# A change to a kernel

A Trainium2 kernel in raw Bass. Each change is traced through the code before it is run; then its result is given, and at the end why.

## The inputs

From the reference program:

~~~python
kernel_name = 'mk_dlrm_tower_d1_rec_r8_b34b01'
~~~

The reference program's inputs, by name, type and shape:

~~~text
r_dense_t: float32 [2048, 256]
ids: int32 [2048, 26]
tbl_0: float32 [1000, 64]
tbl_1: float32 [1000, 64]
tbl_2: float32 [1000, 64]
tbl_3: float32 [125000, 64]
tbl_4: float32 [12500, 64]
tbl_5: float32 [12500, 64]
tbl_6: float32 [12500, 64]
tbl_7: float32 [1000, 64]
tbl_8: float32 [12500, 64]
tbl_9: float32 [12500, 64]
tbl_10: float32 [1000, 64]
tbl_11: float32 [125000, 64]
tbl_12: float32 [125000, 64]
tbl_13: float32 [12500, 64]
tbl_14: float32 [12500, 64]
tbl_15: float32 [1000, 64]
tbl_16: float32 [1250, 64]
tbl_17: float32 [12500, 64]
tbl_18: float32 [1000, 64]
tbl_19: float32 [1000, 64]
tbl_20: float32 [1250, 64]
tbl_21: float32 [1000, 64]
tbl_22: float32 [1000, 64]
tbl_23: float32 [1250, 64]
tbl_24: float32 [1000, 64]
tbl_25: float32 [1250, 64]
W_top1: float32 [768, 512]
b_top1: float32 [512]
W_top2: float32 [512, 256]
b_top2: float32 [256]
W_top3: float32 [256, 1]
L0_rec_Wd: float32 [128, 256]
L0_rec_gd: float32 [128]
L0_rec_bd: float32 [128]
L0_rec_Ws: float32 [128, 64]
L0_rec_gs: float32 [128]
L0_rec_bs: float32 [128]
L0_rec_Wsi: float32 [32, 26]
L0_rec_gsi: float32 [32]
L0_rec_bsi: float32 [32]
L0_rec_Wl: float32 [512, 528]
L0_rec_gl: float32 [512]
L0_rec_bl: float32 [512]
~~~

## The kernel

This version passes the check below. Parts that the changes do not touch are left out, as marked.

~~~python
from contextlib import ExitStack
import numpy as np
import concourse.bass as bass
from concourse import mybir
F32 = mybir.dt.float32
I32 = mybir.dt.int32
ALU = mybir.AluOpType
ACT = mybir.ActivationFunctionType
AX = mybir.AxisListType.X
EPS = 1e-5
VOCAB = [1000, 1000, 1000, 125000, 12500, 12500, 12500, 1000, 12500, 12500, 1000, 125000, 125000,
         12500, 12500, 1000, 1250, 12500, 1000, 1000, 1250, 1000, 1000, 1250, 1000, 1250]
B = 2048
NF = len(VOCAB)
D = 64
E = 128
NP = 32
DD = 256
ML = 512
USED = 384
H1, H2 = 512, 256
SQ = 4
ROWS = SQ * NF
GU = 8
SU = SQ * GU
UB = 4
SB = UB * SU
GB = UB * GU
NB = B // SB
NG = B // SQ
SLOTS = NP + 2
KC = 5
NK = 18
ZROW = NP * SLOTS
PACK = 384
ZPAD = 3 + NP * (SLOTS + 1)
COL_SUM, COL_ONE, COL_ONES = 31, 63, 64
def pair_at(p, k):
    row, slot = divmod(p * SLOTS + 2 + p + k, SLOTS)
    if row >= NP or slot < 2 or slot - 2 == row:
        return None
    return max(row, slot - 2), min(row, slot - 2)
# ... lines 43 to 46 left out
        if pair is None or pair in taken:
# ... lines 48 to 56 left out
def dlrm_kernel(nc, a):
    scratch = nc.dram_tensor("products", (NB, 128, GB, SLOTS), F32, kind="Internal").ap()
    with ExitStack() as ctx:
        def sb(name, shape, dt=F32):
            return ctx.enter_context(nc.sbuf_tensor(name, shape, dt))
        def pb(name):
            return ctx.enter_context(nc.psum_tensor(name, [128, 512], F32))
        def sem(name):
            return ctx.enter_context(nc.semaphore(name))
        eye = sb("eye", [128, 128])
        centre = sb("centre", [128, 128])
        masks = sb("masks", [128, 3, KC, 128])
        row_base = sb("row_base", [ROWS, 1])
        last_one = sb("last_one", [ROWS, D + 1])
        ws = sb("ws", [E, D])
        gs_bs = sb("gs_bs", [E, 2])
        wc = sb("wc", [E, D])
        wc_gs = sb("wc_gs", [E, D + 1])
        wy = sb("wy", [D + 1, E])
        gram = sb("gram", [128, 128])
        wsi = sb("wsi", [ROWS, SQ, NP])
        wsi_sum = sb("wsi_sum", [ROWS, SQ])
        wsi_c = sb("wsi_c", [ROWS, SQ, NP])
        wd = sb("wd", [128, 2, E])
        gd_b = sb("gd_b", [128, E])
# ... lines 82 to 101 left out
        prod = sb("prod", [ROWS, GU, D])
        var_e = sb("var_e", [ROWS, GU])
        var_g = sb("var_g", [ROWS, GU])
        sd_e = sb("sd_e", [ROWS, GU])
        rs_e = sb("rs_e", [ROWS, GU])
        rows_n = sb("rows_n", [ROWS, GU, D])
        ut = sb("ut", [D + 1, GU, SQ * NP])
        y_sq = sb("y_sq", [E, SU, NP])
        y_sum = sb("y_sum", [E, SU])
        y_sd = sb("y_sd", [E, SU])
        y_rs = sb("y_rs", [E, SU])
        feat = sb("feat", [E, UB, SU, SLOTS])
        zs = sb("zs", [128, 2, GU, SLOTS])
# ... lines 115 to 123 left out
        x_full = sb("x_full", [128, E])
# ... lines 125 to 135 left out
        eps_col = sb("eps_col", [128, 1])
        p_t, p_q, p_u, p_z, p_a, p_b = (pb(n) for n in ("p_t", "p_q", "p_u", "p_z", "p_a", "p_b"))
        p_y = ctx.enter_context(nc.psum_tensor("p_y", [128, 1024], F32))
# ... lines 139 to 142 left out
        first_in = sem("first_in")
        x_weights_in = sem("x_weights_in")
# ... lines 145 to 152 left out
        prepared = sem("prepared")
# ... lines 154 to 166 left out
        var_ready = sem("var_ready")
        sd_ready = sem("sd_ready")
        rs_ready = sem("rs_ready")
        rows_ready = sem("rows_ready")
        u_done = sem("u_done")
        ut_ready = sem("ut_ready")
        y_done = sem("y_done")
        sq_ready = sem("sq_ready")
        y_summed = sem("y_summed")
        y_sd_ready = sem("y_sd_ready")
        y_rs_ready = sem("y_rs_ready")
        y_ready = sem("y_ready")
        z_done = sem("z_done")
# ... lines 180 to 183 left out
        dt_ready = sem("dt_ready")
        x_done = sem("x_done")
# ... lines 186 to 188 left out
        x_ready = sem("x_ready")
        xt_done = sem("xt_done")
        xt_ready = sem("xt_ready")
# ... lines 192 to 212 left out
        out_stored = sem("out_stored")
        def after(eng, semaphore, count):
            if not isinstance(count, int) or count > 0:
                eng.wait_ge(semaphore, count)
        def stages(n):
            return n < NB, 1 <= n <= NB, 2 <= n
        def iterations(eng, body, peel=False):
            body(0, 0)
            body(1, 1)
            with eng.Fori(2, NB - 1 if peel else NB) as i:
                body(i, 2)
            if peel:
                body(NB - 1, NB - 1)
            body(NB, NB)
            body(NB + 1, NB + 1)
        def present(n, j):
            units, layer, _ = stages(n)
            return units, (layer if j < 1 else units), (layer if j < 2 else units)
        N_FIRST, N_X, N_TOP = 5, 3, 10
        block = ctx.enter_context(nc.Block())
        @block.sync
        def _(sp):
            sp.dma_start(ids[:], a["ids"].rearrange("(t g s) f -> g t (s f)", g=128, s=SQ)).then_inc(ids_in, 16)
            sp.dma_start(eye[:], a["eye"]).then_inc(eye_in, 16)
            sp.dma_start(row_base[:], a["row_base"]).then_inc(eye_in, 16)
            sp.dma_start(ws[:], a["Ws"]).then_inc(first_in, 16)
            sp.dma_start(centre[:], a["centre"]).then_inc(first_in, 16)
            sp.dma_start(gs_bs[:], a["gs_bs"]).then_inc(first_in, 16)
            sp.dma_start(wsi[:], a["Wsi_blocks"]).then_inc(first_in, 16)
            sp.dma_start(last_one[:], a["last_one"]).then_inc(first_in, 16)
            dense = a["dense"].rearrange("(n g s) d -> n s g d", g=GB, s=SQ)
            def load_dense(i):
                for s in range(SQ):
                    sp.dma_start(dense_x[32 * s:32 * s + 32, :], dense[i, s]).then_inc(dense_x_in, 16)
            def body(i, n):
                units, layer, top = stages(n)
                if n == 0:
                    load_dense(0)
                    sp.dma_start(wd[:], a["WdT"].rearrange("(c p) e -> p c e", p=128)).then_inc(x_weights_in, 16)
                    sp.dma_start(gd_b[:], a["gd_rows"]).then_inc(x_weights_in, 16)
                    sp.dma_start(bd_b[:], a["bd_rows"]).then_inc(x_weights_in, 16)
                    sp.dma_start(w1z[:], a["W1"][0:USED, :].rearrange("(c p) m -> p c m", p=128)).then_inc(top_weights_in, 16)
                    sp.dma_start(gl_bl[:], a["gl_bl"]).then_inc(top_weights_in, 16)
                    sp.dma_start(b1[:], a["b1"]).then_inc(top_weights_in, 16)
                    sp.dma_start(pair_gb[:], a["pair_gb"]).then_inc(top_weights_in, 16)
                    sp.dma_start(masks[:], a["masks"]).then_inc(top_weights_in, 16)
                    sp.dma_start(wl[:], a["Wl_rows"].rearrange("(c p) m -> p c m", p=128)).then_inc(top_weights_in, 16)
                    sp.dma_start(w1[:, 3:5, :], a["W1"][ML:ML + DD, :].rearrange("(c p) m -> p c m", p=128)
                                 ).then_inc(top_weights_in, 16)
                    sp.dma_start(w2[:], a["W2"].rearrange("(c p) m -> p c m", p=128)).then_inc(top_weights_in, 16)
                    sp.dma_start(b2[:], a["b2"]).then_inc(top_weights_in, 16)
                    sp.dma_start(w3[:], a["W3"]).then_inc(top_weights_in, 16)
                for j in range(UB):
                    if j == 2 and n < NB - 1:
                        sp.wait_ge(dt_put, i + 1)
                        load_dense(i + 1)
                    if present(n, j)[2]:
                        of, quarter = (i - 1 if j < 2 else i), (j - 2) % UB
                        sp.wait_ge(zs_ready, UB * i + j - 1)
                        sp.dma_start(scratch[of, :, GU * quarter:GU * quarter + GU, :],
                                     zs[:, j % 2]).then_inc(z_stored[j % 2], 16)
                    if j == 1 and layer:
                        for m in range(2):
                            sp.wait_ge(z_stored[m], 32 * i)
                        sp.sem_inc(read_begun, 1)
                        for s in range(SQ):
                            sp.dma_start(plain[32 * s:32 * s + 32],
                                         scratch[i - 1, 32 * s:32 * s + 32, :, :].rearrange("p g c -> g p c")
                                         ).then_inc(zb_in, 16)
            iterations(sp, body, peel=True)
            sp.wait_ge(out_ready, NB)
            sp.dma_start(a["out"].rearrange("(a b) c -> a (b c)", a=1),
                         y_row[:].rearrange("p n g s -> p (n g s)")).then_inc(out_stored, 16)
            sp.wait_ge(out_stored, 16)
        @block.gpsimd
        def _(pool):
            def body(i):
                for j in range(UB):
                    pool.wait_ge(index_ready, UB * i + j + 1)
                    pool.sem_inc(gather_begun, 1)
                    for g in range(GU):
                        pool.indirect_dma_start(
                            out=rows[:, j, g, :], out_offset=None, in_=a["table"],
                            in_offset=bass.IndirectOffsetOnAxis(ap=index_now[:, j, g:g + 1], axis=0),
                        ).then_inc(gathered[j], 16)
            body(0)
            with pool.Fori(1, NB) as i:
                body(i)
        @block.tensor
        def _(pe):
            pe.wait_ge(eye_in, 32)
            pe.wait_ge(ids_float, 1)
            for t in range(4):
                last = nc.tensor.transpose(p_a[0:ROWS, 128 * t:128 * t + 128], ids_f[:, t, :], eye[:])
            last.then_inc(ids_turned, 1)
            pe.wait_ge(first_in, 16 * N_FIRST)
            nc.tensor.matmul(p_b[:, 0:D], centre[:], ws[:], start=True, stop=True).then_inc(wc_done, 1)
            pe.wait_ge(wc_ready, 2)
            nc.tensor.transpose(p_t[0:D + 1, 0:E], wc_gs[:], eye[:])
            nc.tensor.matmul(p_q[0:D, 0:D], wc[:], wc[:], start=True, stop=True)
            nc.tensor.matmul(p_q[D:2 * D, 0:D], wc[:], wc[:], start=True, stop=True).then_inc(wy_done, 1)
            pe.wait_ge(wsi_ready, 1)
            nc.tensor.matmul(p_u[0:D + 1, 0:SQ * NP], last_one[:], wsi_c[:].rearrange("r s p -> r (s p)"),
                             start=True, stop=True).then_inc(u_const_done, 1)
            pe.wait_ge(units_ready, 1)
            def body(i, n):
                units, layer, top = stages(n)
                for j in range(UB):
                    k = UB * i + j
                    now, lag1, lag2 = present(n, j)
                    if now:
                        pe.wait_ge(gathered[j], 16 * GU * (i + 1))
                        after(pe, et_ready, k)
                        for m in range(GU // 2):
# ... lines 327 to 331 left out
                        after(pe, zt_ready, i - 1)
                        pe.wait_ge(dense_x_in, 64 * (i + 1))
                        for c in range(2):
                            last = nc.tensor.transpose(p_a[:, 128 * c:128 * c + 128],
                                                       dense_x[:, 128 * c:128 * c + 128], eye[:])
                        last.then_inc(dt_put, 1)
                    if lag1:
                        pe.wait_ge(rows_ready, k)
                        after(pe, ut_ready, 2 * (k - 1))
                        for g in range(GU // 2):
                            for h in range(2):
                                last = nc.tensor.matmul(p_u[D * h:D * h + D, 128 * g:128 * g + 128],
                                                        rows_n[:, GU // 2 * h + g, :],
                                                        wsi_c[:].rearrange("r s p -> r (s p)"), start=True, stop=True)
                        last.then_inc(u_done, 1)
# ... lines 347 to 353 left out
                    if j == 0 and top:
                        pe.wait_ge(z_hat_ready, i - 1)
                        for c in range(3):
                            last = nc.tensor.transpose(p_b[:, 128 * c:128 * c + 128],
                                                       z_hat[:, 128 * c:128 * c + 128], eye[:])
                        last.then_inc(hz_done, 1)
                    if j == 2 and units:
                        pe.wait_ge(x_ready, i + 1)
                        nc.tensor.transpose(p_a[:, 128:256], x_full[:], eye[:]).then_inc(xt_done, 1)
                    if j == 3 and top:
                        pe.wait_ge(h2_ready, 2 * (i - 1))
                        for c in range(2):
                            last = nc.tensor.matmul(p_b[0:1, 256:384], w3[:, c:c + 1], h2[:, c, :],
                                                    start=c == 0, stop=c == 1)
                        last.then_inc(out_done, 1)
                    if j == 3 and layer:
# ... lines 370 to 372 left out
                        if units:
                            pe.wait_ge(xt_ready, i + 1)
                        for k4 in range(16):
                            q = k4 % 4
# ... lines 377 to 379 left out
                        pe.wait_ge(sum_put, i)
                        after(pe, out_ready, i - 1)
                        for q, products in enumerate((skew[:, :, 16], skew[:, :, 17], plain[:, :, 1], plain[:, :, 0])):
                            last = nc.tensor.matmul(p_b[32 * q:32 * q + 32, PACK:PACK + 128], products, eye[:],
                                                    start=True, stop=True)
                        last.then_inc(pack_done, 1)
                    if lag1:
                        after(pe, y_ready, k - 1)
                        for h in range(2):
                            pe.wait_ge(ut_ready, 2 * k - 1 + h)
                            last = nc.tensor.matmul(p_y[:, 512 * h:512 * h + 512], wy[:],
                                                    ut[:, 4 * h:4 * h + 4, :].rearrange("d g c -> d (g c)"),
                                                    start=True, stop=True)
                        last.then_inc(y_done, 1)
                    if j == 0 and units:
                        pe.wait_ge(dt_ready, 2 * (i + 1))
                        pe.wait_ge(x_weights_in, 16 * N_X)
                        for c in range(2):
                            last = nc.tensor.matmul(p_a[:, 0:E], dt[:, c, :], wd[:, c, :], start=c == 0, stop=c == 1)
                        last.then_inc(x_done, 1)
                    if lag2:
                        pe.wait_ge(y_ready, k - 1)
                        pe.wait_ge(xt_ready, i if j < 2 else i + 1)
                        after(pe, zs_ready, k - 2)
                        for g in range(GU):
                            for s in range(SQ):
                                f = feat[:, (j - 2) % UB, SQ * g + s, :]
                                last = nc.tensor.matmul(p_z[32 * s:32 * s + 32, SLOTS * g:SLOTS * g + SLOTS],
                                                        f[:, 2:SLOTS], f, start=True, stop=True)
                        last.then_inc(z_done, 1)
                    if n == 0 and j == 2:
                        pe.wait_ge(top_weights_in, 16 * N_TOP)
                        for m in range(4):
                            for c in range(3):
                                last = nc.tensor.matmul(p_b[:, 128 + m:129 + m], w1z[:, c, 128 * m:128 * m + 128],
                                                        gl_bl[:, 1, c:c + 1], start=c == 0, stop=c == 2)
                        last.then_inc(bl_done, 1)
# ... lines 417 to 421 left out
                    if j == 1 and top:
                        pe.wait_ge(dt_ready, 2 * (i - 1))
                        pe.wait_ge(hz_ready, i - 1)
                        for m in range(4):
# ... lines 426 to 447 left out
        def _(act):
            act.wait_ge(units_ready, 1)
            def body(i, n):
                units, layer, top = stages(n)
                for j in range(UB):
                    k = UB * i + j
                    now, lag1, lag2 = present(n, j)
                    if j == 3 and top:
                        act.wait_ge(h2_done, i - 1)
                        after(act, out_done, i - 2)
                        for m in range(2):
                            nc.scalar.activation(h2[:, m, :], p_b[:, 128 * m:128 * m + 128], ACT.Relu,
                                                 bias=b2[:, m:m + 1]).then_inc(h2_ready, 1)
                    if now:
                        act.wait_ge(et_put, k + 1)
                        after(act, q_done, k)
                        nc.scalar.copy(et[:].rearrange("d m r -> d (m r)"), p_t[:, 0:ROWS * GU // 2]).then_inc(et_ready, 1)
                    if j == 0 and top:
                        act.wait_ge(l_var_ready, i - 1)
                        nc.scalar.activation(l_sd[:], l_mv[:, 1:2], ACT.Sqrt, bias=eps_col[:]).then_inc(l_sd_ready, 1)
                    if j == 1 and layer:
                        act.wait_ge(y_summed, k - 1)
                        nc.scalar.activation(y_sd[:], y_sum[:], ACT.Sqrt, bias=eps_col[:], scale=1.0 / NP).then_inc(y_sd_ready, 1)
                    if lag1:
                        act.wait_ge(u_done, k)
                        after(act, y_done, k - 1)
                        for h in range(2):
                            nc.scalar.copy(ut[0:D, GU // 2 * h:GU // 2 * (h + 1), :].rearrange("d g c -> d (g c)"),
                                           p_u[D * h:D * h + D, :]).then_inc(ut_ready, 1)
                    if j == 0 and units:
                        act.wait_ge(dt_put, i + 1)
                        after(act, x_done, i)
                        nc.scalar.copy(dt[:].rearrange("d c b -> d (c b)"), p_a[:, 0:DD]).then_inc(dt_ready, 1)
                        nc.scalar.copy(dt_all[:, i].rearrange("d c b -> d (c b)"), p_a[:, 0:DD]).then_inc(dt_ready, 1)
                    if j == 0 and top:
                        act.wait_ge(hz_done, i - 1)
                        nc.scalar.copy(hz[:].rearrange("d c b -> d (c b)"), p_b[:, 0:USED]).then_inc(hz_ready, 1)
                    if j == 2 and units:
                        act.wait_ge(xt_done, i + 1)
                        after(act, z_done, UB * i)
                        nc.scalar.copy(feat[:].rearrange("e u (g s) c -> e c s (u g)", s=SQ)[:, 0],
                                       p_a[:, 128:256].rearrange("e (s g) -> e s g", s=SQ)).then_inc(xt_ready, 1)
                    if j == 2 and top:
                        act.wait_ge(h1_done, i - 1)
                        after(act, h2_done, i - 2)
                        for m in range(4):
                            nc.scalar.activation(h1[:, m, :], p_b[:, 128 * m:128 * m + 128], ACT.Relu,
                                                 bias=b1z[:, m:m + 1]).then_inc(h1_ready, 1)
                    if j == 3 and top:
                        act.wait_ge(out_done, i - 1)
                        nc.scalar.copy(y_row[:, i - 2, :, :].rearrange("p g s -> p s g"),
                                       p_b[0:1, 256:384].rearrange("p (s g) -> p s g", s=SQ)).then_inc(out_ready, 1)
                    if now:
                        act.wait_ge(var_ready, k + 1)
                        nc.scalar.activation(sd_e[:], var_g[:], ACT.Sqrt).then_inc(sd_ready, 1)
                    if j == 1 and units:
                        act.wait_ge(x_var_ready, i + 1)
                        nc.scalar.activation(x_sd[:], x_mv[:, 1:2], ACT.Sqrt, bias=eps_col[:]).then_inc(x_sd_ready, 1)
                    if j == 3 and layer:
                        act.wait_ge(zt_done, i)
                        after(act, l_done, i - 1)
                        nc.scalar.copy(zt[:, 0:4, :].rearrange("r c b -> r (c b)"), p_a[:]).then_inc(zt_ready, 1)
                    if lag1:
                        act.wait_ge(y_done, k)
                        after(act, y_summed, k - 1)
                        nc.scalar.activation(y_sq[:].rearrange("e b p -> e (b p)"), p_y[:], ACT.Square).then_inc(sq_ready, 1)
                    if lag2:
                        act.wait_ge(z_done, k - 1)
                        after(act, z_stored[j % 2], 16 * (2 * i + (j - 2) // 2))
                        nc.scalar.copy(zs[:, j % 2].rearrange("r g c -> r (g c)"), p_z[:, 0:GU * SLOTS]).then_inc(zs_ready, 1)
                    if lag1 and j > 0:
                        act.wait_ge(y_summed, k)
                        nc.scalar.activation(y_sd[:], y_sum[:], ACT.Sqrt, bias=eps_col[:], scale=1.0 / NP).then_inc(y_sd_ready, 1)
                    if n == 1 and j == 3:
                        act.wait_ge(top_ready, 1)
            iterations(act, body)
        @block.vector
        def _(dve):
            dve.wait_ge(ids_in, 16)
            nc.vector.tensor_copy(ids_f[:], ids[:]).then_inc(ids_float, 1)
            nc.vector.memset(index[:, NG:], 0).then_inc(prepared, 1)
            nc.vector.memset(eps_col[:], EPS).then_inc(prepared, 1)
            nc.vector.memset(gram[:], 0.0).then_inc(prepared, 1)
            dve.wait_ge(ids_turned, 1)
            nc.vector.tensor_scalar(index[:, 0:NG], p_a[0:ROWS, :], row_base[:], None, ALU.add).then_inc(prepared, 1)
            dve.wait_ge(prepared, 4)
            for j in range(UB):
                nc.vector.tensor_copy(index_now[:, j, :], index[:, GU * j:GU * j + GU]).then_inc(index_ready, 1)
            dve.wait_ge(wc_done, 1)
            nc.vector.tensor_copy(wc[:], p_b[:, 0:D]).then_inc(wc_ready, 1)
            nc.vector.tensor_copy(wc_gs[:, D:D + 1], gs_bs[:, 1:2]).then_inc(prepared, 1)
            dve.wait_ge(prepared, 5)
            nc.vector.tensor_scalar(wc_gs[:, 0:D], p_b[:, 0:D], gs_bs[:, 0:1], None, ALU.mult).then_inc(wc_ready, 1)
            nc.vector.tensor_reduce(wsi_sum[:], wsi[:], AX, ALU.add).then_inc(prepared, 1)
            dve.wait_ge(prepared, 6)
            nc.vector.scalar_tensor_tensor(out=wsi_c[:], in0=wsi_sum[:].unsqueeze(2).to_broadcast([ROWS, SQ, NP]),
                                           scalar=-1.0 / NP, in1=wsi[:], op0=ALU.mult, op1=ALU.add).then_inc(wsi_ready, 1)
            nc.vector.memset(feat[:, :, :, 1], 1.0).then_inc(prepared, 1)
            nc.vector.memset(zb[:], 0.0).then_inc(prepared, 1)
            dve.wait_ge(wy_done, 1)
            nc.vector.tensor_copy(wy[:], p_t[0:D + 1, 0:E]).then_inc(prepared, 1)
            for h in range(2):
                nc.vector.tensor_scalar(gram[D * h:D * h + D, D * h:D * h + D], p_q[D * h:D * h + D, 0:D], 1.0 / E,
                                        None, ALU.mult).then_inc(prepared, 1)
            dve.wait_ge(u_const_done, 1)
            nc.vector.tensor_copy(ut[D:D + 1, :, :], p_u[D:D + 1, 0:SQ * NP].unsqueeze(1).to_broadcast([1, GU, SQ * NP])
                                  ).then_inc(prepared, 1)
            dve.wait_ge(prepared, 12)
            nc.vector.sem_inc(units_ready, 1)
            def prepare_layers(part):
                if part == 0:
                    dve.wait_ge(top_weights_in, 16 * N_TOP)
                    for c in range(3):
                        nc.vector.tensor_scalar(w1[:, c, :], w1z[:, c, :], gl_bl[:, 0, c:c + 1], None, ALU.mult
                                                ).then_inc(prepared, 1)
                    for n, (u, v) in enumerate(((0, 1), (0, 3), (1, 2), (2, 3))):
                        nc.vector.tensor_tensor(pair_x[:, n, :], pair_gb[:, u, :], pair_gb[:, v, :], ALU.mult
                                                ).then_inc(prepared, 1)
                elif part == 1:
                    dve.wait_ge(prepared, 19)
                    for c in range(KC):
                        nc.vector.tensor_scalar(fold[:, c, :], masks[:, 0, c, :], pair_x[:, 1, c:c + 1], None, ALU.mult
                                                ).then_inc(prepared, 1)
                    for c in range(KC):
                        nc.vector.tensor_scalar(wk[:, c, :], wl[:, c, :], pair_x[:, 0, c:c + 1], None, ALU.mult
                                                ).then_inc(prepared, 1)
                elif part == 2:
                    for m in (1, 2):
                        dve.wait_ge(prepared, 24 + KC * m)
                        for c in range(KC):
                            nc.vector.scalar_tensor_tensor(
                                out=fold[:, c, :], in0=masks[:, m, c, :], scalar=pair_x[:, m + 1, c:c + 1],
                                in1=fold[:, c, :], op0=ALU.mult, op1=ALU.add).then_inc(prepared, 1)
                    dve.wait_ge(bl_done, 1)
                    nc.vector.tensor_tensor(b1z[:], p_b[:, 128:132], b1[:], ALU.add).then_inc(prepared, 1)
                    nc.vector.memset(skew[:, NP - 1:NP, 17], 1.0).then_inc(prepared, 1)
                    dve.wait_ge(prepared, 41)
                    nc.vector.sem_inc(fold_ready, 1)
                else:
                    dve.wait_ge(fold_done, 1)
                    nc.vector.tensor_tensor(wk[:, KC - 1, :], wk[:, KC - 1, :], p_b[:], ALU.add).then_inc(top_ready, 1)
            def body(i, n):
                units, layer, top = stages(n)
                for j in range(UB):
                    k = UB * i + j
                    now, lag1, _ = present(n, j)
                    if j == 0 and top:
                        dve.wait_ge(l_done, i - 1)
                        nc.vector.bn_stats(l_stat[:], p_b[:]).then_inc(l_stat_ready, 1)
                        dve.wait_ge(top_weights_in, 16 * N_TOP)
                        dve.wait_ge(l_stat_ready, i - 1)
                        nc.vector.bn_aggr(l_mv[:], l_stat[:]).then_inc(l_var_ready, 1)
                        dve.wait_ge(l_sd_ready, i - 1)
                        nc.vector.reciprocal(l_rs[:], l_sd[:]).then_inc(l_rs_ready, 1)
                        dve.wait_ge(l_rs_ready, i - 1)
                        nc.vector.tensor_scalar(z_hat[:], p_b[:, 0:USED], l_mv[:, 0:1], l_rs[:], ALU.subtract, ALU.mult
                                                ).then_inc(z_hat_ready, 1)
                    if now:
                        dve.wait_ge(q_done, k + 1)
                        nc.vector.tensor_tensor(prod[:].rearrange("r g d -> r (g d)"), p_q[0:ROWS, :],
                                                rows[:, j, :, :].rearrange("r g d -> r (g d)"), ALU.mult).then_inc(q_used, 1)
                        dve.wait_ge(q_used, k + 1)
                        nc.vector.tensor_reduce(var_e[:], prod[:], AX, ALU.add).then_inc(var_summed, 1)
                        dve.wait_ge(var_summed, k + 1)
                        nc.vector.tensor_scalar(var_g[:], var_e[:], 0.0, EPS, ALU.max, ALU.add).then_inc(var_ready, 1)
                        dve.wait_ge(sd_ready, k + 1)
                        nc.vector.reciprocal(rs_e[:], sd_e[:]).then_inc(rs_ready, 1)
                        dve.wait_ge(rs_ready, k + 1)
                        after(dve, u_done, k)
                        nc.vector.tensor_tensor(rows_n[:], rows[:, j, :, :], rs_e[:].unsqueeze(2).to_broadcast([ROWS, GU, D]),
                                                ALU.mult).then_inc(rows_ready, 1)
                        nc.vector.tensor_copy(index_now[:, j, :], index[:, bass.ds(GU * (k + UB), GU)]).then_inc(index_ready, 1)
                    if j == 1 and units:
                        dve.wait_ge(x_done, i + 1)
                        nc.vector.bn_stats(x_stat[:], p_a[:, 0:E]).then_inc(x_chain, 1)
                        dve.wait_ge(x_weights_in, 16 * N_X)
                        dve.wait_ge(x_chain, 4 * i + 1)
                        nc.vector.bn_aggr(x_mv[:], x_stat[:]).then_inc(x_var_ready, 1)
# ... lines 626 to 630 left out
                        dve.wait_ge(x_chain, 4 * i + 3)
                        nc.vector.tensor_tensor(x_g[:], x_hat[:], gd_b[:], ALU.mult).then_inc(x_chain, 1)
                        dve.wait_ge(x_chain, 4 * i + 4)
                        nc.vector.tensor_tensor(x_full[:], x_g[:], bd_b[:], ALU.add).then_inc(x_ready, 1)
# ... lines 635 to 655 left out
_TABLES = [f"tbl_{f}" for f in range(NF)]
def kernel(**inputs):
# ... lines 658 to 673 left out
        if q < NP:
            masks[0, n, COL_ONES + p] = 1.0
            masks[1, n, COL_ONES + q] = 1.0
            masks[2, n, COL_ONE] = float(E)
        else:
            masks[1, n, COL_SUM] = 1.0
    last_one = np.zeros((ROWS, D + 1), np.float32)
    last_one[:, D] = 1.0
    base = np.concatenate([[0], np.cumsum(VOCAB)[:-1]]).astype(np.float32)
    def cols(v):
        return v.reshape(-1, 128).T
    arrays = {
        "ids": x["ids"],
        "table": np.concatenate([x[t] for t in _TABLES]),
# ... lines 688 to 700 left out
        "b2": cols(x["b_top2"]),
        "W3": x["W_top3"].reshape(2, 128).T,
        "eye": np.eye(128, dtype=np.float32),
        "centre": (np.eye(E) - 1.0 / E).astype(np.float32),
        "masks": masks.reshape(3, KC, 128, 128).transpose(2, 0, 1, 3),
        "last_one": last_one,
        "row_base": np.tile(base, SQ).reshape(ROWS, 1),
    }
    arrays = {k: np.ascontiguousarray(v) for k, v in arrays.items()}
    nc = _bacc.Bacc("TRN2", target_bir_lowering=False, num_devices=1)
    a = {k: nc.dram_tensor(f"in_{k}", v.shape, mybir.dt.from_np(v.dtype), kind="ExternalInput").ap()
         for k, v in arrays.items()}
    a["out"] = nc.dram_tensor("out_y", (B, 1), F32, kind="ExternalOutput").ap()
# ... lines 714 to 717 left out
~~~

## The check

Each version is built for the chip and then run in the instruction-level simulator with its race detector on. The run must end, and the outputs must be finite and agree with the reference within bounds. A version can fail by a data race, a semaphore race, a deadlock, NaN or inf, wrong values, a read of memory that it has not written, or a refusal by the build. The simulator fills memory that was never written with NaN and refuses most reads of bytes that still belong to an earlier tile. The race detector takes semaphore waits and drains, with what follows from them, as order. Queue order serves between TensorE's matmuls and transposes, except in the row-tile case below; on another engine it does not order a compute instruction's write after an earlier compute instruction's read, whatever the distance. It also counts as data races, when nothing orders them, two engines on one PSUM bank and 32-partition quadrant, reads included; two matmuls from different row tiles of one tiling mode into one bank and quadrant; and two Pool instructions in which different Q7 cores both read or both write the same 16 partitions, the cores being counted from each operand's start partition. A wait on an engine's compute instruction covers its earlier compute instructions. Most reads of SBUF or PSUM bytes last written under another tensor's name are refused, padding included.

## Change 1, to the kernel above

~~~diff
--- before.py
+++ after.py
@@ -3,6 +3,7 @@
 import concourse.bass as bass
 from concourse import mybir
 F32 = mybir.dt.float32
+F32R = mybir.dt.float32r
 I32 = mybir.dt.int32
 ALU = mybir.AluOpType
 ACT = mybir.ActivationFunctionType
@@ -67,12 +68,14 @@
         centre = sb("centre", [128, 128])
         masks = sb("masks", [128, 3, KC, 128])
         row_base = sb("row_base", [ROWS, 1])
-        last_one = sb("last_one", [ROWS, D + 1])
+        last_one = sb("last_one", [ROWS, D + 3])
+        part_rows = sb("part_rows", [D + 3, 4])
         ws = sb("ws", [E, D])
         gs_bs = sb("gs_bs", [E, 2])
         wc = sb("wc", [E, D])
-        wc_gs = sb("wc_gs", [E, D + 1])
-        wy = sb("wy", [D + 1, E])
+        wc_gs = sb("wc_gs", [E, D + 3])
+        wy_high = sb("wy_high", [2 * D, E], F32R)
+        wy_low = sb("wy_low", [D + 3, E], F32R)
         gram = sb("gram", [128, 128])
         wsi = sb("wsi", [ROWS, SQ, NP])
         wsi_sum = sb("wsi_sum", [ROWS, SQ])
@@ -105,7 +108,10 @@
         sd_e = sb("sd_e", [ROWS, GU])
         rs_e = sb("rs_e", [ROWS, GU])
         rows_n = sb("rows_n", [ROWS, GU, D])
-        ut = sb("ut", [D + 1, GU, SQ * NP])
+        ut = sb("ut", [2 * D, GU, SQ * NP], F32R)
+        ut_high = sb("ut_high", [D + 3, GU, SQ * NP], F32R)
+        high = sb("high", [128, 2, 128], F32R)
+        low = sb("low", [128, 2, 128])
         y_sq = sb("y_sq", [E, SU, NP])
         y_sum = sb("y_sum", [E, SU])
         y_sd = sb("y_sd", [E, SU])
@@ -170,6 +176,8 @@
         rows_ready = sem("rows_ready")
         u_done = sem("u_done")
         ut_ready = sem("ut_ready")
+        high_ready = sem("high_ready")
+        low_ready = sem("low_ready")
         y_done = sem("y_done")
         sq_ready = sem("sq_ready")
         y_summed = sem("y_summed")
@@ -228,7 +236,7 @@
         def present(n, j):
             units, layer, _ = stages(n)
             return units, (layer if j < 1 else units), (layer if j < 2 else units)
-        N_FIRST, N_X, N_TOP = 5, 3, 10
+        N_FIRST, N_X, N_TOP = 6, 3, 10
         block = ctx.enter_context(nc.Block())
         @block.sync
         def _(sp):
@@ -240,6 +248,7 @@
             sp.dma_start(gs_bs[:], a["gs_bs"]).then_inc(first_in, 16)
             sp.dma_start(wsi[:], a["Wsi_blocks"]).then_inc(first_in, 16)
             sp.dma_start(last_one[:], a["last_one"]).then_inc(first_in, 16)
+            sp.dma_start(part_rows[:], a["part_rows"]).then_inc(first_in, 16)
             dense = a["dense"].rearrange("(n g s) d -> n s g d", g=GB, s=SQ)
             def load_dense(i):
                 for s in range(SQ):
@@ -308,11 +317,11 @@
             pe.wait_ge(first_in, 16 * N_FIRST)
             nc.tensor.matmul(p_b[:, 0:D], centre[:], ws[:], start=True, stop=True).then_inc(wc_done, 1)
             pe.wait_ge(wc_ready, 2)
-            nc.tensor.transpose(p_t[0:D + 1, 0:E], wc_gs[:], eye[:])
+            nc.tensor.transpose(p_t[0:D + 3, 0:E], wc_gs[:], eye[:])
             nc.tensor.matmul(p_q[0:D, 0:D], wc[:], wc[:], start=True, stop=True)
             nc.tensor.matmul(p_q[D:2 * D, 0:D], wc[:], wc[:], start=True, stop=True).then_inc(wy_done, 1)
             pe.wait_ge(wsi_ready, 1)
-            nc.tensor.matmul(p_u[0:D + 1, 0:SQ * NP], last_one[:], wsi_c[:].rearrange("r s p -> r (s p)"),
+            nc.tensor.matmul(p_u[0:D + 3, 0:SQ * NP], last_one[:], wsi_c[:].rearrange("r s p -> r (s p)"),
                              start=True, stop=True).then_inc(u_const_done, 1)
             pe.wait_ge(units_ready, 1)
             def body(i, n):
@@ -335,9 +344,12 @@
                             last = nc.tensor.transpose(p_a[:, 128 * c:128 * c + 128],
                                                        dense_x[:, 128 * c:128 * c + 128], eye[:])
                         last.then_inc(dt_put, 1)
+                    if j == 2 and units:
+                        pe.wait_ge(x_ready, i + 1)
+                        nc.tensor.transpose(p_a[:, 128:256], x_full[:], eye[:]).then_inc(xt_done, 1)
                     if lag1:
                         pe.wait_ge(rows_ready, k)
-                        after(pe, ut_ready, 2 * (k - 1))
+                        after(pe, low_ready, 2 * (k - 1))
                         for g in range(GU // 2):
                             for h in range(2):
                                 last = nc.tensor.matmul(p_u[D * h:D * h + D, 128 * g:128 * g + 128],
@@ -357,9 +369,6 @@
                             last = nc.tensor.transpose(p_b[:, 128 * c:128 * c + 128],
                                                        z_hat[:, 128 * c:128 * c + 128], eye[:])
                         last.then_inc(hz_done, 1)
-                    if j == 2 and units:
-                        pe.wait_ge(x_ready, i + 1)
-                        nc.tensor.transpose(p_a[:, 128:256], x_full[:], eye[:]).then_inc(xt_done, 1)
                     if j == 3 and top:
                         pe.wait_ge(h2_ready, 2 * (i - 1))
                         for c in range(2):
@@ -383,20 +392,6 @@
                             last = nc.tensor.matmul(p_b[32 * q:32 * q + 32, PACK:PACK + 128], products, eye[:],
                                                     start=True, stop=True)
                         last.then_inc(pack_done, 1)
-                    if lag1:
-                        after(pe, y_ready, k - 1)
-                        for h in range(2):
-                            pe.wait_ge(ut_ready, 2 * k - 1 + h)
-                            last = nc.tensor.matmul(p_y[:, 512 * h:512 * h + 512], wy[:],
-                                                    ut[:, 4 * h:4 * h + 4, :].rearrange("d g c -> d (g c)"),
-                                                    start=True, stop=True)
-                        last.then_inc(y_done, 1)
-                    if j == 0 and units:
-                        pe.wait_ge(dt_ready, 2 * (i + 1))
-                        pe.wait_ge(x_weights_in, 16 * N_X)
-                        for c in range(2):
-                            last = nc.tensor.matmul(p_a[:, 0:E], dt[:, c, :], wd[:, c, :], start=c == 0, stop=c == 1)
-                        last.then_inc(x_done, 1)
                     if lag2:
                         pe.wait_ge(y_ready, k - 1)
                         pe.wait_ge(xt_ready, i if j < 2 else i + 1)
@@ -407,6 +402,25 @@
                                 last = nc.tensor.matmul(p_z[32 * s:32 * s + 32, SLOTS * g:SLOTS * g + SLOTS],
                                                         f[:, 2:SLOTS], f, start=True, stop=True)
                         last.then_inc(z_done, 1)
+                    if lag1:
+                        after(pe, y_ready, k - 1)
+                        for h in range(2):
+                            half = slice(GU // 2 * h, GU // 2 * (h + 1))
+                            pe.wait_ge(low_ready, 2 * k - 1 + h)
+                            nc.tensor.matmul(p_y[:, 512 * h:512 * h + 512], wy_high[:],
+                                             ut[:, half, :].rearrange("d g c -> d (g c)"), start=True, stop=False)
+                            if h == 0:
+                                pe.wait_ge(high_ready, k)
+                            last = nc.tensor.matmul(p_y[:, 512 * h:512 * h + 512], wy_low[:],
+                                                    ut_high[:, half, :].rearrange("d g c -> d (g c)"),
+                                                    start=False, stop=True)
+                        last.then_inc(y_done, 1)
+                    if j == 0 and units:
+                        pe.wait_ge(dt_ready, 2 * (i + 1))
+                        pe.wait_ge(x_weights_in, 16 * N_X)
+                        for c in range(2):
+                            last = nc.tensor.matmul(p_a[:, 0:E], dt[:, c, :], wd[:, c, :], start=c == 0, stop=c == 1)
+                        last.then_inc(x_done, 1)
                     if n == 0 and j == 2:
                         pe.wait_ge(top_weights_in, 16 * N_TOP)
                         for m in range(4):
@@ -462,18 +476,25 @@
                         act.wait_ge(et_put, k + 1)
                         after(act, q_done, k)
                         nc.scalar.copy(et[:].rearrange("d m r -> d (m r)"), p_t[:, 0:ROWS * GU // 2]).then_inc(et_ready, 1)
+                    if j == 2 and units:
+                        act.wait_ge(xt_done, i + 1)
+                        after(act, z_done, UB * i)
+                        nc.scalar.copy(feat[:].rearrange("e u (g s) c -> e c s (u g)", s=SQ)[:, 0],
+                                       p_a[:, 128:256].rearrange("e (s g) -> e s g", s=SQ)).then_inc(xt_ready, 1)
                     if j == 0 and top:
                         act.wait_ge(l_var_ready, i - 1)
                         nc.scalar.activation(l_sd[:], l_mv[:, 1:2], ACT.Sqrt, bias=eps_col[:]).then_inc(l_sd_ready, 1)
-                    if j == 1 and layer:
-                        act.wait_ge(y_summed, k - 1)
-                        nc.scalar.activation(y_sd[:], y_sum[:], ACT.Sqrt, bias=eps_col[:], scale=1.0 / NP).then_inc(y_sd_ready, 1)
                     if lag1:
                         act.wait_ge(u_done, k)
                         after(act, y_done, k - 1)
                         for h in range(2):
                             nc.scalar.copy(ut[0:D, GU // 2 * h:GU // 2 * (h + 1), :].rearrange("d g c -> d (g c)"),
                                            p_u[D * h:D * h + D, :]).then_inc(ut_ready, 1)
+                        act.wait_ge(ut_ready, 2 * k)
+                        nc.scalar.copy(ut_high[0:D], ut[0:D].bitcast(F32)).then_inc(high_ready, 1)
+                    if j == 1 and layer:
+                        act.wait_ge(y_summed, k - 1)
+                        nc.scalar.activation(y_sd[:], y_sum[:], ACT.Sqrt, bias=eps_col[:], scale=1.0 / NP).then_inc(y_sd_ready, 1)
                     if j == 0 and units:
                         act.wait_ge(dt_put, i + 1)
                         after(act, x_done, i)
@@ -482,11 +503,6 @@
                     if j == 0 and top:
                         act.wait_ge(hz_done, i - 1)
                         nc.scalar.copy(hz[:].rearrange("d c b -> d (c b)"), p_b[:, 0:USED]).then_inc(hz_ready, 1)
-                    if j == 2 and units:
-                        act.wait_ge(xt_done, i + 1)
-                        after(act, z_done, UB * i)
-                        nc.scalar.copy(feat[:].rearrange("e u (g s) c -> e c s (u g)", s=SQ)[:, 0],
-                                       p_a[:, 128:256].rearrange("e (s g) -> e s g", s=SQ)).then_inc(xt_ready, 1)
                     if j == 2 and top:
                         act.wait_ge(h1_done, i - 1)
                         after(act, h2_done, i - 2)
@@ -535,7 +551,7 @@
                 nc.vector.tensor_copy(index_now[:, j, :], index[:, GU * j:GU * j + GU]).then_inc(index_ready, 1)
             dve.wait_ge(wc_done, 1)
             nc.vector.tensor_copy(wc[:], p_b[:, 0:D]).then_inc(wc_ready, 1)
-            nc.vector.tensor_copy(wc_gs[:, D:D + 1], gs_bs[:, 1:2]).then_inc(prepared, 1)
+            nc.vector.tensor_copy(wc_gs[:, D:D + 3], gs_bs[:, 1:2].to_broadcast([E, 3])).then_inc(prepared, 1)
             dve.wait_ge(prepared, 5)
             nc.vector.tensor_scalar(wc_gs[:, 0:D], p_b[:, 0:D], gs_bs[:, 0:1], None, ALU.mult).then_inc(wc_ready, 1)
             nc.vector.tensor_reduce(wsi_sum[:], wsi[:], AX, ALU.add).then_inc(prepared, 1)
@@ -545,14 +561,31 @@
             nc.vector.memset(feat[:, :, :, 1], 1.0).then_inc(prepared, 1)
             nc.vector.memset(zb[:], 0.0).then_inc(prepared, 1)
             dve.wait_ge(wy_done, 1)
-            nc.vector.tensor_copy(wy[:], p_t[0:D + 1, 0:E]).then_inc(prepared, 1)
             for h in range(2):
+                nc.vector.tensor_copy(wy_high[D * h:D * h + D, :], p_t[0:D, 0:E]).then_inc(prepared, 1)
                 nc.vector.tensor_scalar(gram[D * h:D * h + D, D * h:D * h + D], p_q[D * h:D * h + D, 0:D], 1.0 / E,
                                         None, ALU.mult).then_inc(prepared, 1)
+            dve.wait_ge(prepared, 12)
+            nc.vector.tensor_tensor(wy_low[0:D, :], p_t[0:D, 0:E], wy_high[0:D, :].bitcast(F32), ALU.subtract
+                                    ).then_inc(prepared, 1)
             dve.wait_ge(u_const_done, 1)
-            nc.vector.tensor_copy(ut[D:D + 1, :, :], p_u[D:D + 1, 0:SQ * NP].unsqueeze(1).to_broadcast([1, GU, SQ * NP])
-                                  ).then_inc(prepared, 1)
-            dve.wait_ge(prepared, 12)
+            for n, (source, rows_out) in enumerate(((p_t[D:D + 3, 0:E], wy_low[D:D + 3, :]),
+                                                    (p_u[D:D + 3, 0:SQ * NP], ut_high[D:D + 3, 0, :]))):
+                nc.vector.tensor_copy(high[D:D + 3, n, :], source).then_inc(prepared, 1)
+                dve.wait_ge(prepared, 14 + 4 * n)
+                nc.vector.tensor_tensor(low[D:D + 3, n, :], source, high[D:D + 3, n, :].bitcast(F32), ALU.subtract
+                                        ).then_inc(prepared, 1)
+                dve.wait_ge(prepared, 15 + 4 * n)
+                nc.vector.tensor_scalar(low[D:D + 3, n, :], low[D:D + 3, n, :], part_rows[D:D + 3, 2 * n + 1:2 * n + 2], None,
+                                        ALU.mult).then_inc(prepared, 1)
+                dve.wait_ge(prepared, 16 + 4 * n)
+                nc.vector.scalar_tensor_tensor(out=rows_out, in0=high[D:D + 3, n, :].bitcast(F32),
+                                               scalar=part_rows[D:D + 3, 2 * n:2 * n + 1], in1=low[D:D + 3, n, :],
+                                               op0=ALU.mult, op1=ALU.add).then_inc(prepared, 1)
+            dve.wait_ge(prepared, 21)
+            nc.vector.tensor_copy(ut_high[D:D + 3, 1:GU, :], ut_high[D:D + 3, 0, :].bitcast(F32).unsqueeze(1)
+                                  .to_broadcast([3, GU - 1, SQ * NP])).then_inc(prepared, 1)
+            dve.wait_ge(prepared, 22)
             nc.vector.sem_inc(units_ready, 1)
             def prepare_layers(part):
                 if part == 0:
@@ -564,7 +597,7 @@
                         nc.vector.tensor_tensor(pair_x[:, n, :], pair_gb[:, u, :], pair_gb[:, v, :], ALU.mult
                                                 ).then_inc(prepared, 1)
                 elif part == 1:
-                    dve.wait_ge(prepared, 19)
+                    dve.wait_ge(prepared, 29)
                     for c in range(KC):
                         nc.vector.tensor_scalar(fold[:, c, :], masks[:, 0, c, :], pair_x[:, 1, c:c + 1], None, ALU.mult
                                                 ).then_inc(prepared, 1)
@@ -573,7 +606,7 @@
                                                 ).then_inc(prepared, 1)
                 elif part == 2:
                     for m in (1, 2):
-                        dve.wait_ge(prepared, 24 + KC * m)
+                        dve.wait_ge(prepared, 34 + KC * m)
                         for c in range(KC):
                             nc.vector.scalar_tensor_tensor(
                                 out=fold[:, c, :], in0=masks[:, m, c, :], scalar=pair_x[:, m + 1, c:c + 1],
@@ -581,7 +614,7 @@
                     dve.wait_ge(bl_done, 1)
                     nc.vector.tensor_tensor(b1z[:], p_b[:, 128:132], b1[:], ALU.add).then_inc(prepared, 1)
                     nc.vector.memset(skew[:, NP - 1:NP, 17], 1.0).then_inc(prepared, 1)
-                    dve.wait_ge(prepared, 41)
+                    dve.wait_ge(prepared, 51)
                     nc.vector.sem_inc(fold_ready, 1)
                 else:
                     dve.wait_ge(fold_done, 1)
@@ -602,6 +635,15 @@
                         dve.wait_ge(l_rs_ready, i - 1)
                         nc.vector.tensor_scalar(z_hat[:], p_b[:, 0:USED], l_mv[:, 0:1], l_rs[:], ALU.subtract, ALU.mult
                                                 ).then_inc(z_hat_ready, 1)
+                    if lag1:
+                        for h in range(2):
+                            half = slice(GU // 2 * h, GU // 2 * (h + 1))
+                            dve.wait_ge(ut_ready, 2 * k - 1 + h)
+                            after(dve, y_done, k - 1)
+                            nc.vector.tensor_tensor(ut[D:2 * D, half, :].rearrange("d g c -> d (g c)"),
+                                                    p_u[D * h:D * h + D, :],
+                                                    ut[0:D, half, :].rearrange("d g c -> d (g c)").bitcast(F32),
+                                                    ALU.subtract).then_inc(low_ready, 1)
                     if now:
                         dve.wait_ge(q_done, k + 1)
                         nc.vector.tensor_tensor(prod[:].rearrange("r g d -> r (g d)"), p_q[0:ROWS, :],
@@ -677,8 +719,10 @@
             masks[2, n, COL_ONE] = float(E)
         else:
             masks[1, n, COL_SUM] = 1.0
-    last_one = np.zeros((ROWS, D + 1), np.float32)
-    last_one[:, D] = 1.0
+    last_one = np.zeros((ROWS, D + 3), np.float32)
+    last_one[:, D:] = 1.0
+    part_rows = np.zeros((D + 3, 4), np.float32)
+    part_rows[D:] = [[1, 0, 1, 0], [1, 0, 0, 1], [0, 1, 1, 0]]
     base = np.concatenate([[0], np.cumsum(VOCAB)[:-1]]).astype(np.float32)
     def cols(v):
         return v.reshape(-1, 128).T
@@ -704,6 +748,7 @@
         "centre": (np.eye(E) - 1.0 / E).astype(np.float32),
         "masks": masks.reshape(3, KC, 128, 128).transpose(2, 0, 1, 3),
         "last_one": last_one,
+        "part_rows": part_rows,
         "row_base": np.tile(base, SQ).reshape(ROWS, 1),
     }
     arrays = {k: np.ascontiguousarray(v) for k, v in arrays.items()}
~~~

### Trace

1. Hunks in order.
- `F32R` is added. `last_one` widens to [104, 67]. `part_rows` [67, 4] is new. `wc_gs` becomes [128, 67]. `wy` becomes `wy_high` [128, 128] and `wy_low` [67, 128], both F32R.
- `ut` becomes [128, 8, 128] F32R. `ut_high` [67, 8, 128], `high` and `low` are new.
- Semaphores `high_ready` and `low_ready` are new. `N_FIRST` goes to 6, with one more DMA on sync.
- PE: the preamble outputs `p_t[0:67]` and `p_u[0:67]` grow. The x_full transpose moves ahead of the u matmuls. The u matmuls wait on `low_ready`. The y and x matmuls move behind the z matmuls. Each y half is now two accumulating matmuls.
- ACT: the xt copy moves up, the deferred `y_sd` moves below the ut copies, and a `ut_high` copy is added.
- DVE: the preamble is rewritten, the `prepared` constants rise by 10, and a lag1 subtraction into `ut[64:128]` is added.
- Host: `last_one` and `part_rows`.

2. Preamble counts. `wsi_sum` brings `prepared` to 6, and the `feat` and `zb` memsets bring it to 8. The h loop adds four, giving 12, which `dve.wait_ge(prepared, 12)` matches. `wy_low` makes 13. For n=0: high 14, low 15, scaled low 16, rows_out 17, with waits 14, 15 and 16. For n=1: 18, 19, 20, 21, with waits 18, 19 and 20. Then wait 21, broadcast copy 22, wait 22. `prepare_layers`: 3+4 gives 29, ten more give 39 (34+5), then 44 (34+10), 49, 50, 51. Every wait equals the full count at its point, so each read-after-write on this queue is covered. The Trainium skill warns that the VectorE drain does not make such reads safe, and the semaphore here does.

3. Does every preamble read have a writer? `first_in` gets ws, centre, gs_bs, wsi, last_one and part_rows, six DMAs, so 96 is the full value. DVE has no direct wait for `part_rows`, but it waits on `wc_done`, which PE raises after `pe.wait_ge(first_in, 16 * N_FIRST)`. `wc_gs` columns 64 to 66 come from the broadcast of `gs_bs[:, 1:2]` and columns 0 to 63 from the scaling. The transpose is issued after `wc_ready` 2, and the second `wc_ready` increment follows `prepared` 5. Every byte the DVE reads in `p_t[64:67]` and `p_u[64:67]` is written.

4. Constant rows. `last_one[:, D:] = 1.0` gives three equal column-sum rows. `part_rows[64:67]` gives bias row factors (high, high, low) and u row factors (high, low, high). Their product sum is hh + hl + lh. The missing low-by-low term is of second order. `ut_high` rows 64 to 66 are written for g=0, then copied to g=1..7 after wait 21. The rows are complete and right.

5. Main arithmetic. `wy_high` holds the rounded weights in both halves. `ut[0:64]` is rounded u, and `ut[64:128]` is `p_u` minus that. The first matmul gives wh·(uh+ul). The second gives wl·uh plus the constant. `start=True` then `start=False` on the same 512-column bank accumulate as the PSUM rules require, and each h has its own bank. K is 128 and 67, and both need the whole 128-row height, so row tiles do not differ. Values agree to near fp32.

6. p_u bank. ACT copies quadrants 0-1 at h=0 and then 2-3 at h=1. DVE waits `ut_ready` 2k-1+h. At k=1 it reads partitions 0:64 after `ut_ready` 1, while ACT may be reading 64:128. Those are different quadrants, which the Trainium skill says may be accessed together. At h=1 it waits for 2, after ACT's last `p_u` read. The next PE write waits `low_ready` 2(k-1), at k=2 the value 2, which also implies ACT is done. No collision.

7. Reuse of ut and ut_high. Could ACT at k+1 overwrite ut while its own copy to `ut_high`, DVE or PE still reads it? ACT waits `y_done` k. PE raises that after `low_ready` 2k and `high_ready` k, so both readers and the matmuls are finished. DVE's write to `ut[64:128]` also waits `y_done` k-1. The ACT read of ut for `ut_high` has `act.wait_ge(ut_ready, 2 * k)`. The h=0 matmul reads the half covered by `low_ready` 2k-1, and h=1 waits 2k. `high_ready` is waited once and covers both halves.

8. Deadlock through the DVE lag1 block, which stands before `now`. At iteration k it needs u_done k. That needs `rows_ready` k from the DVE's previous iteration and `low_ready` 2(k-1), likewise earlier. ACT before its ut copies needs et_put k+1, q_done k, and `l_var_ready` at j=0, which DVE issues ahead of lag1. At j=2 it also needs xt_done. No cycle in the printed lines. For the tail, n=NB has lag1 only at j=0, k=64, and PE, ACT and DVE use the same `present` test.

9. The xt move. PE at j=2 waits `x_ready` i+1, raised by DVE at j=1 with ACT's `x_sd` at j=1. ACT's early copy waits xt_done i+1 and z_done 4i; z_done reaches 4i at PE's j=1. Both precede. `p_a` readers (dt copies, bn_stats) finish before `x_ready`. PE's z at j=2 waits xt_ready i+1, served before ACT's lag1. It closes.

10. z before y. Both wait `y_ready` k-1, so that wait is not newly early. For k-1 with j=0, `y_sd` is deferred to ACT's j=1, now below the ut and ut_high copies. Those need u_done k and y_done k-1, and the PE issues the u matmuls before its z wait. So ACT reaches `y_sd` without z, and the chain runs on. The DVE part using `y_sd` is partly left out; either place, end of j=0 or during j=1, leaves ACT free to reach it. zs_ready k-2 comes from ACT's previous iteration. The x matmul behind y waits dt_ready, which ACT raises after its ut copies and before its y_done k wait. No cycle appears.

11. Operand legality. The subtraction takes one PSUM and one SBUF input, so the two-PSUM limit and the SBUF quadrant rule do not apply. In `scalar_tensor_tensor`, high, low and part_rows all start at partition 64. `wy_low` takes `p_t` plus `wy_high[0:64]`. F32R matmul operands are all written through F32R outputs, and F32 readers use `.bitcast(F32)`. The Trainium skill does not say how a builder treats that rounding. SBUF grows by about 6.5 KiB, a small part of 208 KiB; the full total cannot be formed.

12. Weighing. No fault was found. The riskiest new access is DVE's read of `p_u` beside ACT's, together with the reuse of that bank. `dve.wait_ge(ut_ready, 2 * k - 1 + h)` and `after(pe, low_ready, 2 * (k - 1))` close it. What remains is unseen lines and the builder's view of F32R. The forecast is a pass.

Verdict before the run: it passes the check (chance of passing: 83 in 100).

### Result

The version passed the check.

## Why change 1 passed

A near version failed with a data race:

~~~text
RaceCondition: Single-core race (core 0)
WRITE(high) without proper synchronization with prior op READ(high) which is DVE instruction #25, but this WRITE is only synchronized with DVE instructions through #24.
[cut]
~~~

From that version to this one:

~~~diff
--- before.py
+++ after.py
@@ -111,6 +111,6 @@
         ut = sb("ut", [2 * D, GU, SQ * NP], F32R)
         ut_high = sb("ut_high", [D + 3, GU, SQ * NP], F32R)
-        high = sb("high", [128, 128], F32R)
-        low = sb("low", [128, 128])
+        high = sb("high", [128, 2, 128], F32R)
+        low = sb("low", [128, 2, 128])
         y_sq = sb("y_sq", [E, SU, NP])
         y_sum = sb("y_sum", [E, SU])
@@ -572,14 +572,14 @@
             for n, (source, rows_out) in enumerate(((p_t[D:D + 3, 0:E], wy_low[D:D + 3, :]),
                                                     (p_u[D:D + 3, 0:SQ * NP], ut_high[D:D + 3, 0, :]))):
-                nc.vector.tensor_copy(high[D:D + 3, :], source).then_inc(prepared, 1)
+                nc.vector.tensor_copy(high[D:D + 3, n, :], source).then_inc(prepared, 1)
                 dve.wait_ge(prepared, 14 + 4 * n)
-                nc.vector.tensor_tensor(low[D:D + 3, :], source, high[D:D + 3, :].bitcast(F32), ALU.subtract
+                nc.vector.tensor_tensor(low[D:D + 3, n, :], source, high[D:D + 3, n, :].bitcast(F32), ALU.subtract
                                         ).then_inc(prepared, 1)
                 dve.wait_ge(prepared, 15 + 4 * n)
-                nc.vector.tensor_scalar(low[D:D + 3, :], low[D:D + 3, :], part_rows[D:D + 3, 2 * n + 1:2 * n + 2], None,
+                nc.vector.tensor_scalar(low[D:D + 3, n, :], low[D:D + 3, n, :], part_rows[D:D + 3, 2 * n + 1:2 * n + 2], None,
                                         ALU.mult).then_inc(prepared, 1)
                 dve.wait_ge(prepared, 16 + 4 * n)
-                nc.vector.scalar_tensor_tensor(out=rows_out, in0=high[D:D + 3, :].bitcast(F32),
-                                               scalar=part_rows[D:D + 3, 2 * n:2 * n + 1], in1=low[D:D + 3, :],
+                nc.vector.scalar_tensor_tensor(out=rows_out, in0=high[D:D + 3, n, :].bitcast(F32),
+                                               scalar=part_rows[D:D + 3, 2 * n:2 * n + 1], in1=low[D:D + 3, n, :],
                                                op0=ALU.mult, op1=ALU.add).then_inc(prepared, 1)
             dve.wait_ge(prepared, 21)
~~~

The easiest place to break is the constant-row loop on VectorE, where one pass follows another through the same scratch names. At n=0 `scalar_tensor_tensor` reads `high[D:D + 3, n, :]` and raises `prepared` to 17. At n=1 the first instruction is the `tensor_copy` into `high`. The last wait before that copy is `dve.wait_ge(prepared, 16 + 4 * n)`, which is 16 at n=0 and stands ahead of the read, so nothing between them waits for 17.

The check's rule decides: queue order on an engine other than TensorE does not order a compute instruction's write after an earlier compute instruction's read. In this version `high = sb("high", [128, 2, 128], F32R)` and the index `n` give each pass its own 128 columns, so the two accesses share no bytes.

The near version had one [128, 128] `high`. Its message reports a WRITE of `high` against the READ by DVE instruction #25, synchronized only through #24. Only the n=1 copy writes `high` after a read of it. Counted from 1 without the waits, VectorE's printed instructions make #24 the n=0 `tensor_scalar` and #25 the n=0 `scalar_tensor_tensor`. `low` had no such gap: its n=1 write follows the wait for 18, which covers 17.

The Trainium skill says the next VectorE op waits for the pipe to empty, but adds that an op that is not held starts earlier; its warning about that drain names reads after writes. Whether the near version would go wrong on a chip is not run.

The trace in hindsight. Step 2 recounts correctly: 8, 12, 13, 17, 21, 22, then 29, 39, 44, 49 and 51. It concludes only about "each read-after-write on this queue". The write of `high` at n=1 after the read at n=0, where the near version raced, was not tested. The per-`n` slices that remove it are not named, and step 12 calls the `p_u` overlap the riskiest access instead. Steps 6 and 7 do close `p_u`, `ut` and `ut_high` with the right waits.

The pass settles, for the checker, the F32R doubt of step 11 and the left-out VectorE lines on which step 10 partly rested.

To carry over. When an unrolled VectorE loop reuses a scratch tensor, check that a wait covering the previous pass's last read stands before the next pass's first write, or that each pass has its own slice; waits that cover only reads after writes can leave that pair open.
